# A change to a kernel

A Trainium2 kernel in raw Bass. Each change is traced through the code before it is run; then its result is given, and at the end why.

## The inputs

The reference program's inputs, by name, type and shape:

~~~text
x: float32 [8, 1024, 64]
adj: float32 [1024, 1024]
L0_gnn_H: float32 [1024, 64]
L0_gnn_W: float32 [64, 64]
L0_gnn_W_ind: float32 [64, 64]
L0_gnn_a_node: float32 [64]
L0_gnn_a_gn: float32 [64]
L0_gnn_a_ge: float32 [64]
L0_gnn_fcW: float32 [64, 128]
L0_gnn_fcb: float32 [128]
L0_gnn_av: float32 [128]
L1_gnn_node_embeddings: float32 [1024, 16]
L1_gnn_Wq: float32 [64, 64]
L1_gnn_bq: float32 [64]
L1_gnn_Wk: float32 [64, 64]
L1_gnn_bk: float32 [64]
L1_gnn_Wv: float32 [64, 64]
L2_gnn_embedding: float32 [1024, 16]
L2_gnn_weight: float32 [16, 3, 64, 64]
L2_gnn_bias: float32 [16, 64]
L3_gnn_net_params: float32 [8192]
~~~

## The kernel

This version passes the check below. Parts that the changes do not touch are left out, as marked.

~~~python
from contextlib import ExitStack
import concourse.bass as bass
from concourse import mybir
F32 = mybir.dt.float32
F32R = mybir.dt.float32r
BF16 = mybir.dt.bfloat16
I32 = mybir.dt.int32
ALU = mybir.AluOpType
ACT = mybir.ActivationFunctionType
AX = mybir.AxisListType
P = 128
B = 8
N = 1024
F = 64
E = 64
NT = N // P
BP = B // 2
BF = B * F
HALF = N // 2
D = 16
CHUNKS = 3
ROUND = CHUNKS * P
ROUNDS = -(-P * E // ROUND)
# ... lines 24 to 27 left out
C_ID = 0
C_ID2 = C_ID + P
# ... lines 30 to 32 left out
C_STEP = C_TRI + NT + 1
C_IOTA = C_STEP + ROUNDS + 1
C_PJ = C_IOTA + ROUND
C_M1 = C_PJ + CHUNKS * (ROUNDS + 1)
C_NEGH = C_M1 + 1
CW = C_NEGH + 2 * NT
# ... lines 39 to 44 left out
W_FCB = W_FC + 2 * P
# ... lines 46 to 55 left out
def program(nc, x_nat, x_tr, adj_tr, h_nat, h_tr, consts, weights, w01, w2, emb_bias, out):
    ctx = ExitStack()
    with ctx:
        def sb(name, shape, dt=F32):
            return ctx.enter_context(nc.sbuf_tensor(name, shape, dt))
        stage_sems = []
        def sem(name):
            stage_sems.append(nc.alloc_semaphore(name))
            return stage_sems[-1]
# ... lines 65 to 68 left out
        PS = ctx.enter_context(nc.psum_tensor("PS", [P, 8, 512], F32))
        ADJH = sb("ADJH", [P, NT, N], F32R)
        ADJL = sb("ADJL", [P, NT, N], F32R)
        CN = sb("CN", [P, CW])
        WT = sb("WT", [P, WW])
        SLOT = NT * BF
        SLOTS_IN_ARENA = 7
        arena_at = -(-nc.sbuf_base // 32) * 32
        arena = sb("arena", [P, SLOTS_IN_ARENA * SLOT])
        def rounded(name, column, shape):
            n = 1
            for k in shape[1:]:
                n *= k
            assert column + n <= SLOTS_IN_ARENA * SLOT
            return nc.alloc_sbuf_tensor_at(name, shape, F32R, offset=arena_at + 4 * column)
        def node_major(slot):
            return arena[:, slot * SLOT:(slot + 1) * SLOT].rearrange("p (t c) -> p t c", t=NT)
# ... lines 86 to 89 left out
        def bits(ap):
            return ap.bitcast(F32)
        def wt(at, n, rows=P):
# ... lines 93 to 95 left out
        def groups(ap):
            return ap.rearrange("p (b f) -> p b f", f=F)
        def spread(ap, n=F):
            return ap.unsqueeze(2).broadcast_to([ap.shape[0], ap.shape[1], n])
# ... lines 100 to 115 left out
        def norm_scales(dve, n, at=0, sign=0.5):
# ... lines 117 to 133 left out
        def norm_apply(engine, x, n_at, tiles, graphs, centre=ALU.subtract):
            def scale(t):
# ... lines 136 to 139 left out
        def adjacent(pe, rest, t, acc, high, low, parts=None):
# ... lines 141 to 152 left out
        XN = node_major(5)
        XT = feature_major(0)
        HP = node_major(2)
# ... lines 156 to 171 left out
        LOT, HIT = (arena[:, 4 * SLOT + 3 * N + i * NT * (ROUNDS + 1):4 * SLOT + 3 * N + (i + 1) * NT * (ROUNDS + 1)]
# ... lines 173 to 183 left out
        first_i = sb("first_i", [1, NT + 1], I32)
# ... lines 185 to 188 left out
        HM = sb("HM", [P, NT, 17])
        edges_at, edge_cols = SLOT + SLOT // 2, BP * F
        AG, AGM, AEX, HE = (arena[:, edges_at + i * edge_cols:edges_at + (i + 1) * edge_cols].rearrange("p (q f) -> p q f", f=F)
                            for i in range(4))
        HET = arena[:, edges_at + 4 * edge_cols:edges_at + 5 * edge_cols].rearrange("p (a c) -> p a c", c=P)
        THE = arena[:, edges_at + 5 * edge_cols:edges_at + 7 * edge_cols].rearrange("p (a c) -> p a c", c=P)
        ae = sb("ae", [P, BP])
        SM = sb("SM", [P, 17])
        AGBD = sb("AGBD", [P, B, F])
        DG = arena[:, SLOT:SLOT + B * E].rearrange("p (b e) -> p b e", e=E)
# ... lines 199 to 204 stand in the diff
        consts_in, early_in, weights_in, x_in, hT_in, hN_in, one_ready = (
            sem(s) for s in ("consts_in", "early_in", "weights_in", "x_in", "hT_in", "hN_in", "one_ready"))
        xT_in = [sem(f"xT_in{q}") for q in range(BP)]
        adj_in = [sem(f"adj_in{i}") for i in range(4)]
        adjh_ready, adjl_ready, rest_seen, rest_ready, xwh_ready = (
            sem(s) for s in ("adjh_ready", "adjl_ready", "rest_seen", "rest_ready", "xwh_ready"))
        h_ready, h_out, xw_ready, xw_out = sem("h_ready"), sem("h_out"), sem("xw_ready"), sem("xw_out")
        pick_ready, mask_ready, ws_ready, ws_out = sem("pick_ready"), sem("mask_ready"), sem("ws_ready"), sem("ws_out")
        sc_ready, sc_out, lk_out, lg_in, ex_max, ex_done = (
            sem(s) for s in ("sc_ready", "sc_out", "lk_out", "lg_in", "ex_max", "ex_done"))
        hg_ready, hg_out = sem("hg_ready"), sem("hg_out")
        ind_ready, ind_scale, ind_out = sem("ind_ready"), sem("ind_scale"), sem("ind_out")
        et_ready, et_outA, et_outD = sem("et_ready"), sem("et_outA"), sem("et_outD")
        rz_ready, agg_ready, agg_out, aex_done, he_ready = (
# ... lines 219 to 227 stand in the diff
            return 2 * (q % 2)
        with nc.Block() as block:
            @block.sync
            def _(sp):
                for q in range(BP):
                    sp.dma_start(XT[:, q, :], x_tr[q * P:(q + 1) * P, :]).then_inc(xT_in[q], 16)
                sp.dma_start(hN, h_nat.rearrange("(t p) e -> p t e", p=P)).then_inc(hN_in, 16)
                for t in range(NT):
# ... lines 236 to 241 stand in the diff
                pool.memset(AGBD[:, :, :], 0.0).then_inc(zero_set, 1)
                pool.memset(HM[:, :, :], 0.0).then_inc(zero_set, 1)
                pool.memset(zero16[:, :], 0.0).then_inc(zero_set, 1)
                pool.wait_ge(sl, 1)
                pool.memset(SM[0:64, 16:17], 1.0).then_inc(zero_set, 1)
                for t in range(NT):
# ... lines 248 to 253 stand in the diff
                act.dma_start(maskT, h_tr).then_inc(hT_in, 16)
                act.dma_start(CN[:, :], consts).then_inc(consts_in, 16)
                act.dma_start(WT[:, W_EARLY:WW], weights[:, W_EARLY:WW]).then_inc(weights_in, 16)
                def split_adj(t):
                    act.wait_ge(adj_in[t % 4], 16 * (t // 4 + 1))
                    act.activation(ADJH[:, t, :], RAW[:, t % 4, :], ACT.Copy).then_inc(adjh_ready, 1)
# ... lines 260 to 302 left out
                def industry_out(t):
                    act.wait_ge(ind_scale, t + 1)
                    act.activation(IND[:, t, :], PS[:, 2 + t % 2, :], ACT.Copy, bias=1.0,
                                   scale=rdg[:, t:t + 1]).then_inc(ind_out, 1)
# ... lines 307 to 326 left out
                act.wait_ge(weights_in, 16)
                for par in range(2):
                    act.activation(THE[:, par:BP:2, :], PS[:, 6 + par, 0:2 * P].rearrange("p (a c) -> p a c", c=P), ACT.Tanh,
                                   bias=wt(W_FCB, 1)).then_inc(the_done, 1)
# ... lines 331 to 338 stand in the diff
                    dn[0] += 1
                    ins.then_inc(dstep, 1)
                    dve.wait_ge(dstep, dn[0])
# ... lines 342 to 348 left out
                def largest(q):
                    dve.wait_ge(lg_in, q + 1)
                    dve.tensor_reduce(nmx[:, q:q + 1], logit_banks(q).rearrange("p a n -> p (a n)"), AX.X, ALU.max,
                                      negate=True).then_inc(ex_max, 1)
# ... lines 353 to 396 left out
                dve.wait_ge(kq_ready, 3)
                dve.tensor_copy(first_i[:, :], PS[0:1, 6, 0:NT + 1]).then_inc(first_ready, 1)
                link(dve.tensor_tensor(P1, P1, spread(degS[:, :], E), ALU.add))
                dve.tensor_tensor(P1, P1, eff.rearrange("p (t e) -> p t e", e=E), ALU.mult)
                for table, at in ((LOT, LO), (HIT, HI)):
                    dve.tensor_tensor(table.rearrange("p (t k) -> p t k", t=NT), spread(at[:, :], ROUNDS + 1),
# ... lines 403 to 408 stand in the diff
                    dve.reciprocal(rdg[:, t:t + 1], rdg[:, t:t + 1]).then_inc(ind_scale, 1)
                dve.wait_ge(agg_out, 1)
                link(dve.tensor_scalar(AGM[:, :, :], AG[:, :, :], -1.0, None, ALU.add))
# ... lines 412 to 418 left out
                link(dve.tensor_tensor(AGM[:, :, :], AGM[:, :, :],
                                       wt(W_GE, F).unsqueeze(1).broadcast_to([P, BP, F]), ALU.mult))
                xw_low(3)
                link(dve.tensor_reduce(ae[:, :], AGM[:, :, :], AX.X, ALU.add))
                xw_low(4)
                dve.wait_ge(zero_set, 4)
# ... lines 425 to 431 stand in the diff
                rest_seen_in(6)
                xw_low(7)
                rest_seen_in(7)
                dve.wait_ge(rest_seen, NT)
                dve.tensor_reduce(rest_max[:, NT:NT + 1], rest_max[:, 0:NT], AX.X, ALU.max).then_inc(rest_ready, 1)
# ... lines 437 to 440 left out
                for par in range(2):
                    r = slice(64 * par, 64 * par + 64)
                    ins = dve.tensor_copy(SM[r, B + par:2 * B:2], PS[r, 5, 0:BP])
                link(ins)
# ... lines 445 to 460 stand in the diff
                    pe.wait_ge(early_in, 16)
                    pe.matmul(PS[:, 7, 0:BP * ROWS], wt(W_HT, P), wt(W_A16, BP * ROWS), start=True, stop=True).then_inc(ws_ready, 1)
                    pe.wait_ge(ws_out, 1)
# ... lines 464 to 483 left out
                def logits(q):
                    pe.wait_ge(mask_ready, 2)
                    pe.wait_ge(pick_ready, 1)
                    pe.wait_ge(lk_out, 2)
                    if q >= 2:
                        pe.wait_ge(ex_done, q - 1)
                    for half in range(2):
                        s = slice(half * HALF, (half + 1) * HALF)
                        pe.matmul(logit_banks(q)[:, half, :], PICK[:, tile(q)], LK[:, s], start=True, stop=False, skip_group_check=True)
                        ins = pe.matmul(logit_banks(q)[:, half, :], IDB[:, :], OUTB[:, s], start=False, stop=True, skip_group_check=True)
                    ins.then_inc(lg_in, 1)
# ... lines 495 to 552 left out
                def industry(t):
                    if t == 0:
                        pe.wait_ge(xw_out, NT)
                        pe.wait_ge(one_ready, 1)
                    if t >= 2:
                        pe.wait_ge(ind_out, t - 1)
                    deg = PS[:, t % 2, 0:2]
                    for m in range(NT):
                        pe.matmul(deg, ADJH[:, m, tile(t)], ONR[:, :], start=(m == 0), stop=False, skip_group_check=True)
                    with pe.If(rest > 0):
                        for m in range(NT):
                            pe.matmul(deg, ADJL[:, m, tile(t)], ONR[:, :], start=False, stop=False, skip_group_check=True)
                    adjacent(pe, rest, t, PS[:, 2 + t % 2, :], lambda m: XWH[:, m, :],
                             lambda m: XWL[:, m, :]).then_inc(ind_ready, 1)
# ... lines 567 to 572 left out
                ins.then_inc(fce_ready, 1)
                industry(1)
                pe.wait_ge(the_done, 2)
# ... lines 576 to 638 stand in the diff
                    ins.then_inc(r_ready, 1)
                def turn_nodes():
                    for c in range(CHUNKS):
                        ins = pe.transpose(PS[:, 6, tile(c)], NSF[:, c, :], ident)
                    ins.then_inc(nt_ready, 1)
# ... lines 644 to 647 left out
                def small_sums(t):
# ... lines 649 to 652 left out
                    ins.then_inc(small_ready, 1)
                def gather(t, c):
                    acc = PS[:, bank_of[c], :]
                    pe.matmul(acc, NSG[:, c, :], HPH[:, bass.ds(t, 1), :], start=True, stop=False, skip_group_check=True)
# ... lines 657 to 670 stand in the diff
                pe.wait_ge(selg_ready, 1)
                gather(0, B_)
                gather(0, A_)
                turn_nodes()
                pe.wait_ge(agh_ready, 1)
                pe.wait_ge(agl_ready, 1)
                pe.nop().then_inc(acc_done, 1)
                for t in range(NT):
# ... lines 679 to 683 left out
                    with pe.Fori(first[t], first[t + 1]) as j:
                        k_next, t_next = next_round(j, t, first)
# ... lines 686 to 703 left out
                        pe.wait_ge(z_ready, CHUNKS * j + 3)
                        gather(t_next, A_)
                        turn_nodes()
                        scatter(C_)
                        for c in range(CHUNKS):
# ... lines 709 to 871 stand in the diff
        HRING = 3
        KP = sb("KP", [P, BP, NT, 2])
        th_diff, gT_r, iT_r, gT_o, iT_o, fc_ready, tn_done, av_done, kap_ready, gx_ready, kap_scaled, ig_scaled, ig_ready = (
            sem(s) for s in ("th_diff", "gT_r", "iT_r", "gT_o", "iT_o", "fc_ready", "tn_done", "av_done", "kap_ready",
# ... lines 876 to 881 left out
        with nc.Block() as block:
            @block.vector
            def _(dve):
# ... lines 885 to 890 left out
                for q in range(BP):
# ... lines 892 to 910 left out
                    centre, scale = x1_norm(dve, q, 1)
# ... lines 912 to 916 left out
            def _(pool):
                def apply_norm(q):
                    centre, scale = x1_norm(pool, q, 0)
                    norm_rstd(pool, 2 * NT, 2 * NT * q, q + 1)
                    centre().then_inc(x1_centredP, 1)
                    pool.wait_ge(x1_centredP, q + 1)
                    pool.wait_ge(ln_rstd, q + 1)
                    scale().then_inc(x1_doneP, 1)
                for q in range(BP):
                    pool.wait_ge(iT_r, q + 1)
                    pool.tensor_tensor(X1[:, :, tile(q)], IND[:, :, tile(q)], GN[:, :, tile(q)], ALU.subtract).then_inc(ig_ready, 1)
                    pool.wait_ge(gT_r, q + 1)
                    pool.wait_ge(ig_ready, q + 1)
                    pool.tensor_tensor(GN[:, :, tile(q)], GN[:, :, tile(q)], XN[:, :, tile(q)], ALU.add).then_inc(gx_ready, 1)
                    if q >= 2:
                        apply_norm(q - 2)
                apply_norm(BP - 2)
                apply_norm(BP - 1)
            @block.scalar
            def _(act):
                def features_out(q):
                    for ready, dst, bank, done in ((gT_r, q % 2, 0, gT_o), (iT_r, 2 + q % 2, 2, iT_o)):
# ... lines 939 to 941 left out
                        act.activation(FT[:, dst, :], PS[:, bank:bank + 2, :].rearrange("p a c -> p (a c)"), ACT.Copy,
                                       bias=-1.0).then_inc(done, 1)
# ... lines 944 to 1011 left out
        NMX, ZZ, RZ = SMALLS
# ... lines 1013 to 1039 left out
        with nc.Block() as block:
            @block.sync
            def _(sp):
                sp.wait_ge(avn_ready, PAIRS)
                sp.dma_start(EB, emb_bias).then_inc(eb_in, 16)
                sp.dma_start(W2F, w2).then_inc(w_in, 16)
                sp.dma_start(W01F, w01).then_inc(w_in, 16)
# ... lines 1047 to 1180 left out
            def _(pool):
# ... lines 1182 to 1191 left out
                def apply_norm(q, k):
                    half, x = k % 2, X1[:, (k % 2) * 4:(k % 2) * 4 + 4, tile(q)]
                    centre, scale = norm_apply(pool, x, 2 * NT * q + 8 * half, 4, 2)
# ... lines 1195 to 1213 left out
            def _(dve):
# ... lines 1215 to 1234 left out
                for i in range(PAIRS + 1):
                    q, m = i // NT, i % NT
                    if i < PAIRS:
                        for par in range(2):
                            dve.wait_ge(s1_ready, 2 * i + par + 1)
                            dve.tensor_reduce(NMX[:, i, par:par + 1], banks("S", 2 * i + par), AX.XY, ALU.max,
                                              negate=True).then_inc(max_ready, 1)
# ... lines 1242 to 1259 left out
                centre, scale = norm_apply(dve, X1[:, 4:8, tile(BP - 1)], 2 * NT * (BP - 1) + 8, 4, 2)
                centre().then_inc(centredD, 1)
                dve.wait_ge(centredD, 1)
                dve.wait_ge(ln_rstd, 2 * BP)
                scale().then_inc(x2_doneD, 1)
# ... lines 1265 to 1271 stand in the diff
        AL = rounded("AL", SLOT, [P, NT, BF])
        GH = rounded("GH", 5 * SLOT, [P, BP, N])
        GL = rounded("GL", 6 * SLOT, [P, BP, N])
        WH = rounded("WH", 2 * SLOT, [P, 2, D * F])
# ... lines 1276 to 1283 left out
        kT_ready, k_raw, k_h, k_l, y_ready, acc_step, sy_ready, yp_step, x3_sum = (
            sem(s) for s in ("kT_ready", "k_raw", "k_h", "k_l", "y_ready", "acc_step", "sy_ready", "yp_step", "x3_sum"))
        shift_ready, x3_done, n_h, n_l = (sem(s) for s in ("shift_ready", "x3_done", "n_h", "n_l"))
        xx_ready = sem("xx_ready")
        DH = 8
        DV = 5
# ... lines 1290 to 1297 stand in the diff
            rounds += [(t, j) for j in range(2)] + ([(t + 1, None)] if t + 1 < NT else []) + [(t, j) for j in range(2, UNITS)]
        def four_banks(t, j):
            at = 4 * (j % 2)
            return slice(at, at + 4)
# ... lines 1302 to 1329 left out
        with nc.Block() as block:
            @block.sync
            def _(sp):
                def normalised(q):
                    if q == 0:
                        sp.wait_ge(x4_doneP, 1)
                        sp.wait_ge(x4_doneD, 1)
                    if q == 1:
                        sp.wait_ge(x4_doneP, 2)
                        sp.wait_ge(x4_doneA, NT)
                    if q == 2:
                        sp.wait_ge(x4_doneA, 3 * NT)
                    if q == 3:
                        sp.wait_ge(x4_doneP, 3)
                        sp.wait_ge(x4_doneD, 2)
                for b in range(B):
                    if b % 2 == 0:
                        normalised(b // 2)
                    sp.dma_start(out[b].rearrange("(t p) f -> p t f", p=P), X4[:, :, b * F:(b + 1) * F]).then_inc(stored, 16)
                sp.wait_ge(stored, 16 * B)
            @block.gpsimd
            def _(pool):
# ... lines 1352 to 1744 left out
        at = W_A16 + 2 * B * q + 2 * q
# ... lines 1746 to 1780 left out
~~~

## The check

Each version is built for the chip and then run in the instruction-level simulator with its race detector on. The run must end, and the outputs must be finite and agree with the reference within bounds. A version can fail by a data race, a semaphore race, a deadlock, NaN or inf, wrong values, a read of memory that it has not written, or a refusal by the build. The simulator fills memory that was never written with NaN and refuses most reads of bytes that still belong to an earlier tile.

## Change 1, to the kernel above

~~~diff
--- before.py
+++ after.py
@@ -199,6 +199,8 @@
         SEB = arena[:, SLOT + B * E:SLOT + 2 * B * E].rearrange("p (b e) -> p b e", e=E)
         LGM = arena[:, SLOT + 2 * B * E:SLOT + 4 * B * E].rearrange("p (a b e) -> p a b e", a=2, e=E)
         zero16 = sb("zero16", [P, 512], BF16)
+        spare_at = -(-nc.sbuf_base // 32) * 32
+        spare = sb("spare", [P, 2 * N + BF])
         ONR = sb("ONR", [P, 2], F32R)
         rest_max = sb("rest_max", [P, NT + 1])
         has_rest = sb("has_rest", [1, 1], I32)
@@ -219,9 +221,53 @@
             sem(s) for s in ("rz_ready", "agg_ready", "agg_out", "aex_done", "he_ready"))
         heT_ready, heT_out, fce_ready, the_done, se_ready, sm_ready, seB_ready, seB_out = (
             sem(s) for s in ("heT_ready", "heT_out", "fce_ready", "the_done", "se_ready", "sm_ready", "seB_ready", "seB_out"))
-        zero_set, dstep, degT_ready, kq_ready, first_ready, sl = (
-            sem(s) for s in ("zero_set", "dstep", "degT_ready", "kq_ready", "first_ready", "sl"))
+        zero_set, dstep, degT_ready, kq_ready, first_ready, sl, agbd_ready, hm_ready = (
+            sem(s) for s in ("zero_set", "dstep", "degT_ready", "kq_ready", "first_ready", "sl", "agbd_ready", "hm_ready"))
         dn = [0]
+        GN = node_major(1)
+        HPH = rounded("HPH", 0, [P, NT, BF])
+        HPL = rounded("HPL", 2 * SLOT, [P, NT, BF])
+        S1 = arena[:, 6 * SLOT:6 * SLOT + CHUNKS * BF].rearrange("p (c k) -> p c k", k=BF)
+        AGS = nc.alloc_sbuf_tensor_at("AGS", [P, BF], F32R, offset=spare_at + 4 * (N))
+        AGM1 = nc.alloc_sbuf_tensor_at("AGM1", [P, BF], F32R, offset=spare_at + 4 * (N + BF))
+        SELF = nc.alloc_sbuf_tensor_at("SELF", [P, CHUNKS, P], F32R, offset=spare_at + 4 * (0))
+        SELG = nc.alloc_sbuf_tensor_at("SELG", [P, CHUNKS, P], F32R, offset=spare_at + 4 * (ROUND))
+        NSG = nc.alloc_sbuf_tensor_at("NSG", [P, CHUNKS, P], F32R, offset=spare_at + 4 * (2 * N))
+        S0 = arena[:, 4 * SLOT:4 * SLOT + CHUNKS * BF].rearrange("p (c k) -> p c k", k=BF)
+        NSF = arena[:, 4 * SLOT + CHUNKS * BF:4 * SLOT + CHUNKS * BF + ROUND].rearrange("p (c n) -> p c n", n=P)
+        EST = arena[:, 4 * SLOT + CHUNKS * BF + ROUND:4 * SLOT + CHUNKS * BF + 2 * ROUND].rearrange("p (c n) -> p c n", n=P)
+        NST = arena[:, 4 * SLOT + 3 * N + BF:4 * SLOT + 3 * N + BF + ROUND].rearrange("p (c n) -> p c n", n=P)
+        TS = sb("TS", [P, CHUNKS, 17])
+        LG = sb("LG", [P, CHUNKS, B])
+        TH = sb("TH", [P, CHUNKS, B])
+        XC = sb("XC", [P, CHUNKS, B])
+        BE = sb("BE", [P, CHUNKS, B])
+        CC = sb("CC", [P, CHUNKS, B])
+        ZS = sb("ZS", [P, NT, B])
+        iota = CN[:, C_IOTA:C_IOTA + ROUND].rearrange("p (c n) -> p c n", n=P)
+        SMALL_AT, ZN_AT = CHUNKS * E, 0
+        A_, B_, C_ = range(CHUNKS)
+        bank_of = (0, 1, 0)
+        fold_ready, agh_ready, agl_ready, agn_ready, hph_ready, hpl_ready = (
+            sem(s) for s in ("fold_ready", "agh_ready", "agl_ready", "agn_ready", "hph_ready", "hpl_ready"))
+        ns_half, ns_ready, r_ready, nt_ready, nst_out, est_ready, sT_ready, self_ready, nsg_ready, selg_ready, small_ready = (
+            sem(s) for s in ("ns_half", "ns_ready", "r_ready", "nt_ready", "nst_out", "est_ready", "sT_ready", "self_ready",
+                             "nsg_ready", "selg_ready", "small_ready"))
+        ts_ready, lg_ready, thh_ready, xc_ready, be_ready, cc_ready, gath_ready, m_ready, z_ready, e_ready, t_ready, w_ready = (
+            sem(s) for s in ("ts_ready", "lg_ready", "thh_ready", "xc_ready", "be_ready", "cc_ready", "gath_ready", "m_ready",
+                             "z_ready", "e_ready", "t_ready", "w_ready"))
+        acc_done, acc_out, rn_ready, g_done = (sem(s) for s in ("acc_done", "acc_out", "rn_ready", "g_done"))
+        def first_rounds(eng):
+            eng.wait_ge(first_ready, 1)
+            return [eng.value_load(first_i[0:1, t:t + 1], min_val=0, max_val=NT * ROUNDS) for t in range(NT + 1)]
+        def next_round(j, t, first):
+            k = nc.s_assert_within(j - first[t], 0, ROUNDS - 1, skip_runtime_bounds_check_because="a tile takes at most ROUNDS rounds")
+            if t + 1 == NT:
+                return k + 1, t
+            more = nc.s_assert_within(j + 1 < first[t + 1], 0, 1, skip_runtime_bounds_check_because="a comparison")
+            k_next = nc.s_assert_within((k + 1) * more, 0, ROUNDS, skip_runtime_bounds_check_because="k is at most ROUNDS - 1")
+            t_next = nc.s_assert_within(t + 1 - more, t, t + 1, skip_runtime_bounds_check_because="more is 0 or 1")
+            return k_next, t_next
         def logit_banks(q):
             return PS[:, 4 + 2 * (q % 2):6 + 2 * (q % 2), :]
         def turn_bank(q):
@@ -236,6 +282,10 @@
                     if t >= 4:
                         sp.wait_ge(adjl_ready, t - 3)
                     sp.dma_start(RAW[:, t % 4, :], adj_tr[t * P:(t + 1) * P, :]).then_inc(adj_in[t % 4], 16)
+                sp.wait_ge(ind_ready, NT)
+                sp.dma_start(XN.rearrange("p t (b f) -> p t b f", f=F),
+                             x_nat.rearrange("(t p) b f -> p t b f", p=P)).then_inc(x_in, 16)
+                sp.wait_ge(x_in, 16)
             @block.gpsimd
             def _(pool):
                 pool.memset(SM[:, :], 0.0).then_inc(sl, 1)
@@ -248,6 +298,29 @@
                     pool.wait_ge(adj_in[t % 4], 16 * (t // 4 + 1))
                     pool.wait_ge(adjh_ready, t + 1)
                     pool.tensor_tensor(ADJL[:, t, :], RAW[:, t % 4, :], bits(ADJH[:, t, :]), ALU.subtract).then_inc(adjl_ready, 1)
+                def low(t):
+                    pool.wait_ge(hph_ready, t + 1)
+                    pool.tensor_tensor(HPL[:, t, :], HP[:, t, :], bits(HPH[:, t, :]), ALU.subtract).then_inc(hpl_ready, 1)
+                low(0)
+                low(1)
+                first = first_rounds(pool)
+                for t in range(NT):
+                    with pool.Fori(first[t], first[t + 1]) as j:
+                        pool.wait_ge(xc_ready, j + 1)
+                        pool.wait_ge(acc_done, j + 1)
+                        pool.tensor_tensor(CC[:, :, :], XC[:, :, :], TS[:, :, 16:17].broadcast_to([P, CHUNKS, B]),
+                                           ALU.mult).then_inc(cc_ready, 1)
+                        pool.wait_ge(cc_ready, j + 1)
+                        for c in range(CHUNKS):
+                            pool.wait_ge(t_ready, CHUNKS * j + (c + 1))
+                            pool.tensor_tensor(groups(S1[:, c, :]), groups(S1[:, c, :]), spread(CC[:, c, :]),
+                                               ALU.mult).then_inc(w_ready, 1)
+                    if t + 2 < NT:
+                        low(t + 2)
+                    if t >= 1:
+                        pool.wait_ge(rn_ready, t)
+                        pool.tensor_tensor(groups(GN[:, t - 1, :]), groups(GN[:, t - 1, :]), spread(ZS[:, t - 1, :]),
+                                           ALU.mult).then_inc(g_done, 1)
             @block.scalar
             def _(act):
                 act.dma_start(WT[:, 0:W_EARLY], weights[:, 0:W_EARLY]).then_inc(early_in, 16)
@@ -331,8 +404,70 @@
                 industry_out(1)
                 act.wait_ge(seB_ready, 1)
                 act.activation(SEB[:, :, :], PS[:, 5, :].rearrange("p (b e) -> p b e", e=E), ACT.Copy).then_inc(seB_out, 1)
-                for t in range(2, NT):
-                    industry_out(t)
+                industry_out(2)
+                def high(t):
+                    act.activation(HPH[:, t, :], HP[:, t, :], ACT.Copy).then_inc(hph_ready, 1)
+                def edges_out(dst, done):
+                    act.activation(dst[:, :, :], PS[:, 6, 0:ROUND].rearrange("p (c n) -> p c n", n=P), ACT.Copy).then_inc(done, 1)
+                def nodes_copy():
+                    act.activation(NSG[:, :, :], NSF[:, :, :], ACT.Copy).then_inc(nsg_ready, 1)
+                def tanh():
+                    act.activation(TH[:, :, :], TS[:, :, 0:B], ACT.Tanh).then_inc(thh_ready, 1)
+                def sigmoid():
+                    act.activation(BE[:, :, :], TH[:, :, :], ACT.Copy, scale=0.5, bias=0.5).then_inc(be_ready, 1)
+                def likely():
+                    act.activation(XC[:, :, :], LG[:, :, :], ACT.Exp).then_inc(xc_ready, 1)
+                act.wait_ge(fold_ready, 1)
+                act.activation(AGS[:, :], PS[:, 7, :], ACT.Copy).then_inc(agh_ready, 1)
+                high(0)
+                first = first_rounds(act)
+                industry_out(3)
+                act.wait_ge(agl_ready, 1)
+                act.activation(AGM1[:, :], bits(AGS[:, :]), ACT.Copy, scale=-1.0).then_inc(agn_ready, 1)
+                high(1)
+                industry_out(4)
+                industry_out(5)
+                act.wait_ge(sT_ready, 1)
+                edges_out(SELF, self_ready)
+                nodes_copy()
+                edges_out(SELG, selg_ready)
+                industry_out(6)
+                act.wait_ge(ts_ready, 1)
+                tanh()
+                act.wait_ge(thh_ready, 1)
+                sigmoid()
+                act.wait_ge(lg_ready, 1)
+                likely()
+                industry_out(7)
+                for t in range(NT):
+                    with act.Fori(first[t], first[t + 1]) as j:
+                        def grow(c):
+                            act.wait_ge(z_ready, CHUNKS * j + (c + 1))
+                            act.activation(S1[:, c, :], S0[:, c, :], ACT.Exp, bias=CN[:, C_M1:C_M1 + 1]).then_inc(e_ready, 1)
+                        act.wait_ge(nt_ready, j + 1)
+                        act.wait_ge(acc_done, j + 1)
+                        act.activation(NST[:, :, :], PS[:, 6, 0:ROUND].rearrange("p (c n) -> p c n", n=P), ACT.Copy).then_inc(nst_out, 1)
+                        grow(A_)
+                        grow(B_)
+                        act.wait_ge(sT_ready, j + 2)
+                        act.wait_ge(small_ready, j + 1)
+                        edges_out(SELF, self_ready)
+                        act.wait_ge(gath_ready, CHUNKS * j + 3)
+                        nodes_copy()
+                        edges_out(SELG, selg_ready)
+                        grow(C_)
+                        act.wait_ge(ts_ready, j + 2)
+                        tanh()
+                        act.wait_ge(thh_ready, j + 2)
+                        sigmoid()
+                        act.wait_ge(lg_ready, j + 2)
+                        act.wait_ge(cc_ready, j + 1)
+                        likely()
+                    if t + 2 < NT:
+                        high(t + 2)
+                    act.wait_ge(acc_done, first[t + 1] + 1)
+                    act.activation(GN[:, t, :], PS[:, 4, :], ACT.Copy)
+                    act.activation(ZS[:, t, :], PS[:, 7, ZN_AT:ZN_AT + B], ACT.Copy).then_inc(acc_out, 1)
             @block.vector
             def _(dve):
                 def link(ins):
@@ -403,6 +538,20 @@
                                       CN[:, C_STEP:C_STEP + ROUNDS + 1].unsqueeze(1).broadcast_to([P, NT, ROUNDS + 1]), ALU.subtract)
                 for t in range(2, 5):
                     rest_seen_in(t)
+                def from_first(at):
+                    return dve.tensor_scalar(NSF[:, :, :], iota, LOT[:, bass.ds(at, 1)], None, ALU.is_ge)
+                def to_last(at):
+                    return dve.scalar_tensor_tensor(NSF[:, :, :], iota, HIT[:, bass.ds(at, 1)], NSF[:, :, :], ALU.is_lt, ALU.mult)
+                def edges(k):
+                    for c in range(CHUNKS):
+                        ins = dve.tensor_scalar(EST[:, c, :].rearrange("p (k e) -> p k e", k=2),
+                                                PS[:, 5, c * E:(c + 1) * E].unsqueeze(1).broadcast_to([P, 2, E]),
+                                                CN[:, bass.ds(C_PJ + CHUNKS * k + c, 1)], None, ALU.is_equal)
+                    ins.then_inc(est_ready, 1)
+                def small_out():
+                    dve.tensor_copy(TS[:, :, :], PS[:, 5, SMALL_AT:SMALL_AT + 17 * CHUNKS].rearrange("p (c k) -> p c k", k=17)).then_inc(ts_ready, 1)
+                def logits():
+                    dve.tensor_scalar(LG[:, :, :], TS[:, :, B:2 * B], 0.0, None, ALU.min).then_inc(lg_ready, 1)
                 def industry_scale(t):
                     dve.wait_ge(ind_ready, t + 1)
                     link(dve.tensor_scalar(rdg[:, t:t + 1], PS[:, t % 2, 0:1], 1.0, None, ALU.max))
@@ -425,7 +574,8 @@
                 for par in range(2):
                     r = slice(64 * par, 64 * par + 64)
                     dve.tensor_scalar(SM[r, par:B:2], ae[r, :], 0.5, None, ALU.mult)
-                    dve.tensor_copy(AGBD[r, par:B:2, :], AG[r, :, :])
+                    ins = dve.tensor_copy(AGBD[r, par:B:2, :], AG[r, :, :])
+                ins.then_inc(agbd_ready, 1)
                 xw_low(5)
                 rest_seen_in(5)
                 xw_low(6)
@@ -445,16 +595,77 @@
                 dve.tensor_tensor(DG[:, :, :], CN[:, C_ID2:C_ID2 + E].unsqueeze(1).broadcast_to([P, B, E]),
                                   spread(SM[:, B:2 * B], E), ALU.mult).then_inc(sm_ready, 1)
                 industry_scale(1)
+                first = first_rounds(dve)
                 dve.wait_ge(seB_out, 1)
+                from_first(0).then_inc(ns_half, 1)
+                dve.wait_ge(ns_half, 1)
+                to_last(0).then_inc(ns_ready, 1)
                 industry_scale(2)
                 for t in range(NT):
                     link(dve.tensor_tensor(LGM[:, t % 2, :, :], SEB[:, :, :],
                                            limN[:, t:t + 1, :].broadcast_to([P, B, E]), ALU.min))
-                    dve.tensor_reduce(HM[:, t, B:2 * B], LGM[:, t % 2, :, :], AX.X, ALU.max, negate=True)
-                    if t % 3 == 2:
-                        industry_scale(3 + t // 3)
-                for t in range(5, NT):
-                    industry_scale(t)
+                    ins = dve.tensor_reduce(HM[:, t, B:2 * B], LGM[:, t % 2, :, :], AX.X, ALU.max, negate=True)
+                    if t == 2:
+                        industry_scale(3)
+                        dve.wait_ge(agh_ready, 1)
+                        dve.tensor_tensor(AGS[64:128, :], PS[64:128, 7, :], bits(AGS[64:128, :]), ALU.subtract).then_inc(agl_ready, 1)
+                    if t == 4:
+                        dve.wait_ge(r_ready, 1)
+                        edges(0)
+                    if t == 5:
+                        industry_scale(4)
+                ins.then_inc(hm_ready, 1)
+                industry_scale(5)
+                industry_scale(6)
+                dve.wait_ge(small_ready, 1)
+                small_out()
+                dve.wait_ge(ts_ready, 1)
+                logits()
+                industry_scale(7)
+                for t in range(NT):
+                    with dve.Fori(first[t], first[t + 1]) as j:
+                        k_next, t_next = next_round(j, t, first)
+                        at = t_next * (ROUNDS + 1) + k_next
+                        def mix(c, nth):
+                            dve.wait_ge(gath_ready, CHUNKS * j + nth)
+                            dve.tensor_tensor(groups(S0[:, c, :]), groups(PS[:, bank_of[c], :]), spread(BE[:, c, :]),
+                                              ALU.mult).then_inc(m_ready, 1)
+                        def shift(c, nth):
+                            dve.wait_ge(m_ready, CHUNKS * j + nth)
+                            dve.tensor_tensor(S0[:, c, :], S0[:, c, :], PS[:, 2 + bank_of[c], :], ALU.add).then_inc(z_ready, 1)
+                        def bend(c):
+                            dve.wait_ge(e_ready, CHUNKS * j + (c + 1))
+                            dve.scalar_tensor_tensor(S1[:, c, :], S1[:, c, :], 1.0, S0[:, c, :], ALU.min, ALU.max).then_inc(t_ready, 1)
+                        dve.wait_ge(be_ready, j + 1)
+                        mix(B_, 1)
+                        mix(A_, 2)
+                        dve.wait_ge(selg_ready, j + 1)
+                        dve.wait_ge(nt_ready, j + 1)
+                        from_first(at).then_inc(ns_half, 1)
+                        shift(A_, 2)
+                        dve.wait_ge(ns_half, j + 2)
+                        to_last(at).then_inc(ns_ready, 1)
+                        shift(B_, 1)
+                        bend(A_)
+                        dve.wait_ge(r_ready, j + 2)
+                        dve.wait_ge(sT_ready, j + 1)
+                        edges(k_next)
+                        mix(C_, 3)
+                        bend(B_)
+                        shift(C_, 3)
+                        dve.wait_ge(small_ready, j + 2)
+                        dve.wait_ge(cc_ready, j + 1)
+                        small_out()
+                        bend(C_)
+                        dve.wait_ge(ts_ready, j + 2)
+                        logits()
+                    if t >= 1:
+                        dve.wait_ge(acc_out, t)
+                        dve.reciprocal(ZS[:, t - 1, :], ZS[:, t - 1, :]).then_inc(rn_ready, 1)
+                dve.wait_ge(acc_out, NT)
+                dve.reciprocal(ZS[:, NT - 1, :], ZS[:, NT - 1, :]).then_inc(rn_ready, 1)
+                dve.wait_ge(rn_ready, NT)
+                dve.tensor_tensor(groups(GN[:, NT - 1, :]), groups(GN[:, NT - 1, :]), spread(ZS[:, NT - 1, :]), ALU.mult)
             @block.tensor
             def _(pe):
                 def node_scores():
@@ -576,63 +787,12 @@
                 for q in range(BP):
                     ins = pe.matmul(PS[:, 5, q:q + 1], THE[:, q, :], wt(W_AV, 1), start=True, stop=True)
                 ins.then_inc(se_ready, 1)
+                pe.wait_ge(agbd_ready, 1)
+                pe.matmul(PS[:, 7, :], CN[:, C_ID2:C_ID2 + P], AGBD[:, :, :].rearrange("p b f -> p (b f)"),
+                          start=True, stop=True).then_inc(fold_ready, 1)
                 industry(2)
                 pe.wait_ge(sm_ready, 1)
                 pe.matmul(PS[:, 5, :], ones, DG[:, :, :].rearrange("p b e -> p (b e)"), start=True, stop=True).then_inc(seB_ready, 1)
-                for t in range(3, NT):
-                    industry(t)
-        GN = node_major(1)
-        HPH = rounded("HPH", 0, [P, NT, BF])
-        HPL = rounded("HPL", 2 * SLOT, [P, NT, BF])
-        S1 = arena[:, 6 * SLOT:6 * SLOT + CHUNKS * BF].rearrange("p (c k) -> p c k", k=BF)
-        AGS = rounded("AGS", 6 * SLOT + CHUNKS * BF, [P, BF])
-        AGM1 = rounded("AGM1", 6 * SLOT + CHUNKS * BF + BF, [P, BF])
-        SELF = rounded("SELF", 6 * SLOT + CHUNKS * BF + 2 * BF, [P, CHUNKS, P])
-        SELG = rounded("SELG", 6 * SLOT + CHUNKS * BF + 2 * BF + ROUND, [P, CHUNKS, P])
-        NSG = rounded("NSG", 6 * SLOT + CHUNKS * BF + 2 * BF + 2 * ROUND, [P, CHUNKS, P])
-        S0 = arena[:, 4 * SLOT:4 * SLOT + CHUNKS * BF].rearrange("p (c k) -> p c k", k=BF)
-        NSF = arena[:, 4 * SLOT + CHUNKS * BF:4 * SLOT + CHUNKS * BF + ROUND].rearrange("p (c n) -> p c n", n=P)
-        EST = arena[:, 4 * SLOT + CHUNKS * BF + ROUND:4 * SLOT + CHUNKS * BF + 2 * ROUND].rearrange("p (c n) -> p c n", n=P)
-        NST = arena[:, 4 * SLOT + 3 * N + BF:4 * SLOT + 3 * N + BF + ROUND].rearrange("p (c n) -> p c n", n=P)
-        TS = sb("TS", [P, CHUNKS, 17])
-        LG = sb("LG", [P, CHUNKS, B])
-        TH = sb("TH", [P, CHUNKS, B])
-        XC = sb("XC", [P, CHUNKS, B])
-        BE = sb("BE", [P, CHUNKS, B])
-        CC = sb("CC", [P, CHUNKS, B])
-        ZS = sb("ZS", [P, NT, B])
-        iota = CN[:, C_IOTA:C_IOTA + ROUND].rearrange("p (c n) -> p c n", n=P)
-        SMALL_AT, ZN_AT = CHUNKS * E, 0
-        A_, B_, C_ = range(CHUNKS)
-        bank_of = (0, 1, 0)
-        fold_ready, agh_ready, agl_ready, agn_ready, hph_ready, hpl_ready = (
-            sem(s) for s in ("fold_ready", "agh_ready", "agl_ready", "agn_ready", "hph_ready", "hpl_ready"))
-        ns_half, ns_ready, r_ready, nt_ready, nst_out, est_ready, sT_ready, self_ready, nsg_ready, selg_ready, small_ready = (
-            sem(s) for s in ("ns_half", "ns_ready", "r_ready", "nt_ready", "nst_out", "est_ready", "sT_ready", "self_ready",
-                             "nsg_ready", "selg_ready", "small_ready"))
-        ts_ready, lg_ready, thh_ready, xc_ready, be_ready, cc_ready, gath_ready, m_ready, z_ready, e_ready, t_ready, w_ready = (
-            sem(s) for s in ("ts_ready", "lg_ready", "thh_ready", "xc_ready", "be_ready", "cc_ready", "gath_ready", "m_ready",
-                             "z_ready", "e_ready", "t_ready", "w_ready"))
-        acc_done, acc_out, rn_ready, g_done = (sem(s) for s in ("acc_done", "acc_out", "rn_ready", "g_done"))
-        def first_rounds(eng):
-            return [eng.value_load(first_i[0:1, t:t + 1], min_val=0, max_val=NT * ROUNDS) for t in range(NT + 1)]
-        def next_round(j, t, first):
-            k = nc.s_assert_within(j - first[t], 0, ROUNDS - 1, skip_runtime_bounds_check_because="a tile takes at most ROUNDS rounds")
-            if t + 1 == NT:
-                return k + 1, t
-            more = nc.s_assert_within(j + 1 < first[t + 1], 0, 1, skip_runtime_bounds_check_because="a comparison")
-            k_next = nc.s_assert_within((k + 1) * more, 0, ROUNDS, skip_runtime_bounds_check_because="k is at most ROUNDS - 1")
-            t_next = nc.s_assert_within(t + 1 - more, t, t + 1, skip_runtime_bounds_check_because="more is 0 or 1")
-            return k_next, t_next
-        with nc.Block() as block:
-            @block.sync
-            def _(sp):
-                sp.dma_start(XN.rearrange("p t (b f) -> p t b f", f=F),
-                             x_nat.rearrange("(t p) b f -> p t b f", p=P)).then_inc(x_in, 16)
-                sp.wait_ge(x_in, 16)
-            @block.tensor
-            def _(pe):
-                first = first_rounds(pe)
                 def edge_rows(t):
                     for c in range(CHUNKS):
                         ins = pe.matmul(PS[:, 5, c * E:(c + 1) * E], NSF[:, c, :], P1[:, bass.ds(t, 1), :], start=True, stop=True)
@@ -657,14 +817,21 @@
                     pe.matmul(acc, NSG[:, c, :], HPL[:, bass.ds(t, 1), :], start=False, stop=False, skip_group_check=True)
                     pe.matmul(acc, SELG[:, c, :], AGM1[:, :], start=False, stop=True, skip_group_check=True)
                     pe.matmul(PS[:, 2 + bank_of[c], :], SELG[:, c, :], AGS[:, :], start=True, stop=True).then_inc(gath_ready, 1)
-                pe.matmul(PS[:, 7, :], CN[:, C_ID2:C_ID2 + P], AGBD[:, :, :].rearrange("p b f -> p (b f)"),
-                          start=True, stop=True).then_inc(fold_ready, 1)
+                industry(3)
+                pe.wait_ge(seB_out, 1)
                 pe.wait_ge(ns_ready, 1)
                 edge_rows(0)
+                industry(4)
+                first = first_rounds(pe)
+                industry(5)
                 pe.wait_ge(est_ready, 1)
                 turn_edges()
+                industry(6)
                 pe.wait_ge(self_ready, 1)
+                pe.wait_ge(hm_ready, 1)
                 small_sums(0)
+                industry(7)
+                pe.wait_ge(ind_out, NT)
                 pe.wait_ge(agn_ready, 1)
                 pe.wait_ge(hpl_ready, 1)
                 pe.wait_ge(nsg_ready, 1)
@@ -709,163 +876,6 @@
                             ins = pe.matmul(PS[:, 7, ZN_AT:ZN_AT + B], NST[:, c, :], CC[:, c, :], start=False, stop=True,
                                             skip_group_check=True)
                         ins.then_inc(acc_done, 1)
-            @block.vector
-            def _(dve):
-                first = first_rounds(dve)
-                def from_first(at):
-                    return dve.tensor_scalar(NSF[:, :, :], iota, LOT[:, bass.ds(at, 1)], None, ALU.is_ge)
-                def to_last(at):
-                    return dve.scalar_tensor_tensor(NSF[:, :, :], iota, HIT[:, bass.ds(at, 1)], NSF[:, :, :], ALU.is_lt, ALU.mult)
-                def edges(k):
-                    for c in range(CHUNKS):
-                        ins = dve.tensor_scalar(EST[:, c, :].rearrange("p (k e) -> p k e", k=2),
-                                                PS[:, 5, c * E:(c + 1) * E].unsqueeze(1).broadcast_to([P, 2, E]),
-                                                CN[:, bass.ds(C_PJ + CHUNKS * k + c, 1)], None, ALU.is_equal)
-                    ins.then_inc(est_ready, 1)
-                def small_out():
-                    dve.tensor_copy(TS[:, :, :], PS[:, 5, SMALL_AT:SMALL_AT + 17 * CHUNKS].rearrange("p (c k) -> p c k", k=17)).then_inc(ts_ready, 1)
-                def logits():
-                    dve.tensor_scalar(LG[:, :, :], TS[:, :, B:2 * B], 0.0, None, ALU.min).then_inc(lg_ready, 1)
-                from_first(0).then_inc(ns_half, 1)
-                dve.wait_ge(ns_half, 1)
-                to_last(0).then_inc(ns_ready, 1)
-                dve.wait_ge(agh_ready, 1)
-                dve.tensor_tensor(AGS[64:128, :], PS[64:128, 7, :], bits(AGS[64:128, :]), ALU.subtract).then_inc(agl_ready, 1)
-                dve.wait_ge(r_ready, 1)
-                edges(0)
-                dve.wait_ge(small_ready, 1)
-                small_out()
-                dve.wait_ge(ts_ready, 1)
-                logits()
-                for t in range(NT):
-                    with dve.Fori(first[t], first[t + 1]) as j:
-                        k_next, t_next = next_round(j, t, first)
-                        at = t_next * (ROUNDS + 1) + k_next
-                        def mix(c, nth):
-                            dve.wait_ge(gath_ready, CHUNKS * j + nth)
-                            dve.tensor_tensor(groups(S0[:, c, :]), groups(PS[:, bank_of[c], :]), spread(BE[:, c, :]),
-                                              ALU.mult).then_inc(m_ready, 1)
-                        def shift(c, nth):
-                            dve.wait_ge(m_ready, CHUNKS * j + nth)
-                            dve.tensor_tensor(S0[:, c, :], S0[:, c, :], PS[:, 2 + bank_of[c], :], ALU.add).then_inc(z_ready, 1)
-                        def bend(c):
-                            dve.wait_ge(e_ready, CHUNKS * j + (c + 1))
-                            dve.scalar_tensor_tensor(S1[:, c, :], S1[:, c, :], 1.0, S0[:, c, :], ALU.min, ALU.max).then_inc(t_ready, 1)
-                        dve.wait_ge(be_ready, j + 1)
-                        mix(B_, 1)
-                        mix(A_, 2)
-                        dve.wait_ge(selg_ready, j + 1)
-                        dve.wait_ge(nt_ready, j + 1)
-                        from_first(at).then_inc(ns_half, 1)
-                        shift(A_, 2)
-                        dve.wait_ge(ns_half, j + 2)
-                        to_last(at).then_inc(ns_ready, 1)
-                        shift(B_, 1)
-                        bend(A_)
-                        dve.wait_ge(r_ready, j + 2)
-                        dve.wait_ge(sT_ready, j + 1)
-                        edges(k_next)
-                        mix(C_, 3)
-                        bend(B_)
-                        shift(C_, 3)
-                        dve.wait_ge(small_ready, j + 2)
-                        dve.wait_ge(cc_ready, j + 1)
-                        small_out()
-                        bend(C_)
-                        dve.wait_ge(ts_ready, j + 2)
-                        logits()
-                    if t >= 1:
-                        dve.wait_ge(acc_out, t)
-                        dve.reciprocal(ZS[:, t - 1, :], ZS[:, t - 1, :]).then_inc(rn_ready, 1)
-                dve.wait_ge(acc_out, NT)
-                dve.reciprocal(ZS[:, NT - 1, :], ZS[:, NT - 1, :]).then_inc(rn_ready, 1)
-                dve.wait_ge(rn_ready, NT)
-                dve.tensor_tensor(groups(GN[:, NT - 1, :]), groups(GN[:, NT - 1, :]), spread(ZS[:, NT - 1, :]), ALU.mult)
-            @block.scalar
-            def _(act):
-                first = first_rounds(act)
-                def high(t):
-                    act.activation(HPH[:, t, :], HP[:, t, :], ACT.Copy).then_inc(hph_ready, 1)
-                def edges_out(dst, done):
-                    act.activation(dst[:, :, :], PS[:, 6, 0:ROUND].rearrange("p (c n) -> p c n", n=P), ACT.Copy).then_inc(done, 1)
-                def nodes_copy():
-                    act.activation(NSG[:, :, :], NSF[:, :, :], ACT.Copy).then_inc(nsg_ready, 1)
-                def tanh():
-                    act.activation(TH[:, :, :], TS[:, :, 0:B], ACT.Tanh).then_inc(thh_ready, 1)
-                def sigmoid():
-                    act.activation(BE[:, :, :], TH[:, :, :], ACT.Copy, scale=0.5, bias=0.5).then_inc(be_ready, 1)
-                def likely():
-                    act.activation(XC[:, :, :], LG[:, :, :], ACT.Exp).then_inc(xc_ready, 1)
-                act.wait_ge(fold_ready, 1)
-                act.activation(AGS[:, :], PS[:, 7, :], ACT.Copy).then_inc(agh_ready, 1)
-                high(0)
-                act.wait_ge(agl_ready, 1)
-                act.activation(AGM1[:, :], bits(AGS[:, :]), ACT.Copy, scale=-1.0).then_inc(agn_ready, 1)
-                act.wait_ge(sT_ready, 1)
-                edges_out(SELF, self_ready)
-                nodes_copy()
-                edges_out(SELG, selg_ready)
-                high(1)
-                act.wait_ge(ts_ready, 1)
-                tanh()
-                act.wait_ge(thh_ready, 1)
-                sigmoid()
-                act.wait_ge(lg_ready, 1)
-                likely()
-                for t in range(NT):
-                    with act.Fori(first[t], first[t + 1]) as j:
-                        def grow(c):
-                            act.wait_ge(z_ready, CHUNKS * j + (c + 1))
-                            act.activation(S1[:, c, :], S0[:, c, :], ACT.Exp, bias=CN[:, C_M1:C_M1 + 1]).then_inc(e_ready, 1)
-                        act.wait_ge(nt_ready, j + 1)
-                        act.wait_ge(acc_done, j + 1)
-                        act.activation(NST[:, :, :], PS[:, 6, 0:ROUND].rearrange("p (c n) -> p c n", n=P), ACT.Copy).then_inc(nst_out, 1)
-                        grow(A_)
-                        grow(B_)
-                        act.wait_ge(sT_ready, j + 2)
-                        act.wait_ge(small_ready, j + 1)
-                        edges_out(SELF, self_ready)
-                        act.wait_ge(gath_ready, CHUNKS * j + 3)
-                        nodes_copy()
-                        edges_out(SELG, selg_ready)
-                        grow(C_)
-                        act.wait_ge(ts_ready, j + 2)
-                        tanh()
-                        act.wait_ge(thh_ready, j + 2)
-                        sigmoid()
-                        act.wait_ge(lg_ready, j + 2)
-                        act.wait_ge(cc_ready, j + 1)
-                        likely()
-                    if t + 2 < NT:
-                        high(t + 2)
-                    act.wait_ge(acc_done, first[t + 1] + 1)
-                    act.activation(GN[:, t, :], PS[:, 4, :], ACT.Copy)
-                    act.activation(ZS[:, t, :], PS[:, 7, ZN_AT:ZN_AT + B], ACT.Copy).then_inc(acc_out, 1)
-            @block.gpsimd
-            def _(pool):
-                first = first_rounds(pool)
-                def low(t):
-                    pool.wait_ge(hph_ready, t + 1)
-                    pool.tensor_tensor(HPL[:, t, :], HP[:, t, :], bits(HPH[:, t, :]), ALU.subtract).then_inc(hpl_ready, 1)
-                low(0)
-                low(1)
-                for t in range(NT):
-                    with pool.Fori(first[t], first[t + 1]) as j:
-                        pool.wait_ge(xc_ready, j + 1)
-                        pool.wait_ge(acc_done, j + 1)
-                        pool.tensor_tensor(CC[:, :, :], XC[:, :, :], TS[:, :, 16:17].broadcast_to([P, CHUNKS, B]),
-                                           ALU.mult).then_inc(cc_ready, 1)
-                        pool.wait_ge(cc_ready, j + 1)
-                        for c in range(CHUNKS):
-                            pool.wait_ge(t_ready, CHUNKS * j + (c + 1))
-                            pool.tensor_tensor(groups(S1[:, c, :]), groups(S1[:, c, :]), spread(CC[:, c, :]),
-                                               ALU.mult).then_inc(w_ready, 1)
-                    if t + 2 < NT:
-                        low(t + 2)
-                    if t >= 1:
-                        pool.wait_ge(rn_ready, t)
-                        pool.tensor_tensor(groups(GN[:, t - 1, :]), groups(GN[:, t - 1, :]), spread(ZS[:, t - 1, :]),
-                                           ALU.mult).then_inc(g_done, 1)
         FT = feature_major(0)
         X1 = node_major(3)
         TNH = feature_major(2)
@@ -1265,7 +1275,7 @@
         X2 = node_major(3)
         XA = node_major(4)
         X3 = node_major(3)
-        XX = sb("XX", [P, B, 2, F])
+        XX = spare[:, 0:N].rearrange("p (b k f) -> p b k f", b=B, f=F)
         ZH = rounded("ZH", 5 * SLOT, [P, NT, BF])
         ZL = rounded("ZL", 6 * SLOT, [P, NT, BF])
         AH = rounded("AH", 0, [P, NT, BF])
@@ -1290,8 +1300,8 @@
         DA = DH - DV
         UNITS = BP
         SYS = 4
-        SY = sb("SY", [P, SYS, 4 * F])
-        YP = [AGBD[:, :, :].rearrange("p b f -> p (b f)"), sb("YP", [P, BF])[:, :]]
+        SY = spare[:, N:2 * N].rearrange("p (i c) -> p i c", i=SYS)
+        YP = [AGBD[:, :, :].rearrange("p b f -> p (b f)"), spare[:, 2 * N:2 * N + BF]]
         NORMS = [(0, 2), (2, 2), (4, 2), (6, 1), (7, 1)]
         rounds = [(0, None)]
         for t in range(NT):
~~~

### Trace

1. The hunks, in order.
- `spare` [P, 2N+BF] added, with `spare_at`.
- `agbd_ready`, `hm_ready` added; declarations of the second block moved up; `AGS`, `AGM1`, `SELF`, `SELG`, `NSG` leave arena slot 6 for `spare`; `first_rounds` waits on `first_ready`.
- SP: load of `XN` (slot 5) after `ind_ready >= NT`.
- Pool: `low(0)`, `low(1)` and the round loop appended.
- ACT: prologue interleaved with `industry_out(2..7)`; banks 7, 6, 2, 3; round loop appended.
- DVE: helpers moved; `agbd_ready` increment; prologue interleaved with `industry_scale`; writes `NSF`, `EST` (slot 4); reads banks 7, 5.
- PE: fold matmul into bank 7 before `industry(2)`; second block's header removed; prologue interleaved with `industry(3..7)`; waits on `seB_out`, `hm_ready`, `ind_out`.
- Old second-block bodies deleted.
- `XX`, `SY`, `YP[1]` become views of `spare`.

2. Space. `spare` is 2560 columns, 10240 bytes per partition. Removed: `XX` 1024, `SY` 1024, `YP` 512 columns, also 10240 bytes. The total is unchanged apart from alignment. Inside `spare`: `SELF` 0..384, `SELG` 384..768, `AGS` 1024..1536, `AGM1` 1536..2048, `NSG` 2048..2432. These are disjoint and end below 2560. The aliasing idiom matches `rounded`. `XX`, `SY`, `YP[1]` are used blocks later and are mutually disjoint.

3. What goes with the removed block boundary. In the old code these had no wait against first-block work: `high(0)`, `low(0)`, `from_first(0)`, the `XN` load, the fold matmul, `edge_rows(0)`, `turn_edges`, `small_sums(0)`, `gather`. Each now needs its own order.

4. Can the merged prologue stall? PE order: fold, ind2, seB, ind3, `edge_rows(0)`, ind4, ind5, `turn_edges`, ind6, `small_sums(0)`, ind7. `industry(t)` needs `ind_out >= t-1`, that is `industry_out(t-2)`.
- ind3 needs out(1), issued before ACT's `seB_ready` wait.
- DVE: `seB_out`, `ns_ready`, scale(2), scale(3) (ind3 done), `agh_ready` (ACT after out(2), fold done), `r_ready`, `edges(0)`, scale(4).
- ind4 needs out(2); ind5 needs out(3), which needs scale(3), available.
- ind6 needs out(4): ACT passes `agl_ready`, then scale(4) follows ind4.
- `self_ready` needs out(5), so scale(5), after `hm_ready` and ind5; then `sT_ready` from `turn_edges`.
- ind7 needs out(5). out(6) needs scale(6), after ind6. `small_ready`, `ts_ready`, `lg_ready` follow; scale(7), out(7) bring `ind_out` to 8.
No cycle appears. `ind_scale` still counts 1..8 in order.

5. New semaphores. `agbd_ready` and `hm_ready` get one increment each and are awaited at 1. `agbd_ready` rides on the `par = 1` copy and `hm_ready` on the `t = 7` reduce, the last writers in the DVE queue, which the Trainium skill's PSUM page calls strict FIFO. `first_ready` is incremented once; four engines wait for 1.

6. Bank 7. The earlier reader is ACT's tanh on `PS[:, 6 + par, ...]`; PE executes `pe.wait_ge(the_done, 2)` before the fold. ACT copies after `fold_ready`; DVE reads `PS[64:128, 7]` after `agh_ready`, so the two readers are serial. Later writes to bank 7 come after `agn_ready`, which follows `agl_ready`. Ordered.

7. Bank 5. `edge_rows(0)` writes after `seB_out`; `edges(0)` reads after `r_ready`; `small_sums(0)` follows `est_ready`; `small_out` waits on `small_ready`. Each hand-over has its wait.

8. Bank 6. The last readers before `turn_edges`: the tanh (`the_done`) and `tensor_copy(first_i, PS[0:1, 6, ...])`, which PE also awaits through `first_rounds(pe)`. ACT's copies wait on `sT_ready`; `turn_nodes` follows `selg_ready`. Closed by those lines.

9. Banks 0 to 3. `gather(0, B_)` writes banks 1 and 3 after `ind_out >= 8`; out(7) waited on `ind_scale >= 8`, so DVE's reads of banks 0, 1 are finished too.

10. `P1`, `LOT`, `HIT`. `P1` is written on DVE without an increment, but `ns_ready` comes from a later DVE instruction. `LOT` and `HIT` are read as pointer scalars after many intervening DVE instructions and `link` waits. `nodes_copy` reads `NSF` after `sT_ready`, reached through `est_ready`, after `to_last(0)`.

11. `from_first(0)` writes `NSF`, columns 4·4096+1536 to +1920; `EST` takes +1920 to +2304. `LOT`/`HIT` start at +3072 with 8·23 = 184 columns each (ROUNDS = ceil(8192/384) = 22), ending at +3440, below `NST` at +3584. Which first-block tensors occupy slot 4 columns 0..3072 is in lines left out. The write follows `seB_out`, late in the edge chain.

12. `high(0)` writes `HPH[:, 0, :]`, slot 0, the bytes of `XT`. It follows `industry_out(2)` on ACT, chained to `industry(0)`, which waited on `xw_out >= NT`; the PE readers of `XT` precede that if `XT` feeds only the early products, whose lines are left out. It reads `HP`; the writer is left out.

13. `low(t)` writes `HPL[:, t, :]`, declared `rounded("HPL", 2 * SLOT, ...)`, the bytes of `HP = node_major(2)`, in place. `low(0)` waits only on `hph_ready >= 1`. Does a first-block reader of `HP` remain? Node scores and the aggregation come before `agg_out`, which DVE awaits before `agbd_ready`, fold, `fold_ready`, `high(0)`. The chain covers any reader upstream of `AG`. `gather(0, ·)` waits on `hpl_ready >= 1`.

14. The `XN` load writes slot 5 after `ind_ready >= 8`. `XWH` and `XWL` are read by `adjacent`, and the last increment rides on its returned matmul, so PE reads are done. Their slots, and those of `RAW` and `IND`, are left out. Moving `AGS` and the others out of slot 6 fits slot 6 staying live through `industry(7)`. `S1` in slot 6 is first written by `grow(A_)`, after `z_ready`, after `gather`, after `ind_out >= 8`. `S0` likewise.

15. `GN` (slot 1) overlays `DG`, `SEB`, `LGM` and the edge buffers. ACT first writes `GN[:, 0]` after `acc_done`, downstream of `hm_ready` and `seB_out`. No overlap in time.

16. Names. DVE's new `logits` is local to its function; PE's is separate. `groups`, `spread`, `first_i`, `HP` are defined above the first block. Round-loop waits are unchanged: at j = 0 `ns_half >= 2`, `r_ready >= 2`, each one prologue increment plus one trip. Semaphore count grows by two, with all first-block and second-block semaphores live together as before; whether they are released per stage is left out. On SP, `ind_ready >= 8` is met only by the eighth increment.

17. Weighing. No printed line shows a cycle, an unordered bank access, an overlap inside `spare` or an illegal operand. The residual risk is a data race on arena bytes whose earlier tenants are left out (slots 0, 4, 5). The riskiest new access is the `XN` load into slot 5, closed by `sp.wait_ge(ind_ready, NT)`; next is `high(0)` over `XT`, closed through `industry_out(2)`. The version is expected to pass.

Verdict before the run: it passes the check (chance of passing: 60 in 100).

### Result

The version passed the check. It also gave the right result on a Trainium2 chip.

## Why change 1 passed

A near version deadlocked:

~~~text
DeadlockException: Deadlock detected!
simulate(): machine quiescent with 50 timeline(s) still parked — deadlock:
  core 0 I-116: parked on SemWait { wait: SyncWait { sync_type: semaphore, id: 170, ant_name: Some("hph_ready"), wait_mode: sem_ge_imm, wait_value: Some(1), wait_reg: None }, receive_overhead_ns: 35 }
  core 0 I-1240: parked on SemWait { wait: SyncWait { sync_type: semaphore, id: 167, ant_name: Some("agh_ready"), wait_mode: sem_ge_imm, wait_value: Some(1), wait_reg: None }, receive_overhead_ns: 7 }
[cut]
~~~

From that version to this one:

~~~diff
--- before.py
+++ after.py
@@ -597,6 +597,4 @@
                 industry_scale(1)
                 first = first_rounds(dve)
-                dve.wait_ge(agh_ready, 1)
-                dve.tensor_tensor(AGS[64:128, :], PS[64:128, 7, :], bits(AGS[64:128, :]), ALU.subtract).then_inc(agl_ready, 1)
                 dve.wait_ge(seB_out, 1)
                 from_first(0).then_inc(ns_half, 1)
@@ -610,4 +608,6 @@
                     if t == 2:
                         industry_scale(3)
+                        dve.wait_ge(agh_ready, 1)
+                        dve.tensor_tensor(AGS[64:128, :], PS[64:128, 7, :], bits(AGS[64:128, :]), ALU.subtract).then_inc(agl_ready, 1)
                     if t == 4:
                         dve.wait_ge(r_ready, 1)
~~~

The weakest place was the interleaving of the old second block's prologue with `industry_scale` on DVE and `industry_out` on ACT: both queues now run in one block and wait on each other. The rule comes from the code: a wait must not stand in front of an increment that the awaited producer itself needs.

ACT increments `agh_ready` only after `industry_out(2)`, which holds `act.wait_ge(ind_scale, t + 1)`, so `ind_scale >= 3`. The third increment comes from DVE's `industry_scale(2)`. The passing version puts `dve.wait_ge(agh_ready, 1)` under `if t == 2:`, after `industry_scale(2)` and `industry_scale(3)`, so ACT can reach the `AGS` copy.

The near version put that wait right after `first_rounds(dve)`, before `industry_scale(2)`. DVE parks on `agh_ready >= 1` with `ind_scale` at 2, ACT stands in `industry_out(2)`, and neither moves. I-1240, parked on `agh_ready`, matches that DVE wait: the message names no engine, but PE's own `pe.wait_ge(agh_ready, 1)` stands behind `pe.wait_ge(ns_ready, 1)`, whose increment DVE has not issued. I-116, parked on `hph_ready >= 1`, is likely Pool's `low(0)`, since `high(0)` stands behind the same ACT wait. ACT's own wait is not in the printed part of the message; that half of the cycle is read from the code.

The trace in hindsight. Step 4 decided it: it listed scale(2) and scale(3) on DVE ahead of `agh_ready` and placed the ACT copy after out(2), the order that the near version broke.

Steps 11, 12, 13 and 14 rested on left-out lines: the earlier tenants of slots 0, 4 and 5, the writer of `HP`, the slots of `XWH`, `XWL`, `RAW`, `IND`. Step 14's remark on slot 6 was an inference; step 16 left the release of semaphores open. The pass settles these for this run: the build accepted space and semaphores, and no race was reported on the arena bytes. The chip run gave the right result, which does not prove the order on every schedule.

To carry over. When a block boundary is removed and two stages are interleaved in the same engine queues, take each moved wait, find what its producer waits on earlier in its own queue, follow those waits back through the other engines, and check that the waiting engine has already issued every increment that they need from it.
